# A change to a kernel

A Trainium2 kernel in Tile for eight cores. Each change is traced through the code before it is run; then its result is given, and at the end why.

## The inputs

From the reference program:

~~~python
kernel_name = 'mk_flamingo_gated_d1_seqx_r4_1e13eb'
~~~

The reference program's inputs, by name, type and shape, before any split over the cores:

~~~text
x: bfloat16 [2, 1024, 256]
ctx_1024: bfloat16 [2, 77, 256]
g_xattn: bfloat16 [1]
g_ffn: bfloat16 [1]
L0_xattn_Wq: bfloat16 [256, 512]
L0_xattn_Wk: bfloat16 [256, 512]
L0_xattn_Wv: bfloat16 [256, 512]
L0_xattn_Wo: bfloat16 [512, 256]
L0_xattn_bo: bfloat16 [256]
L0_ffn_w1: bfloat16 [1024, 256]
L0_ffn_b1: bfloat16 [1024]
L0_ffn_w2: bfloat16 [256, 1024]
L0_ffn_b2: bfloat16 [256]
~~~

## The kernel

This version passes the check below.

~~~python
from concourse import bass, mybir
from concourse.libnrt import PhysicalAddress, get_dma_mask_from_physical, logical_to_physical_core_id
BF = mybir.dt.bfloat16
F16 = mybir.dt.float16
F32 = mybir.dt.float32
I16 = mybir.dt.int16
I8 = mybir.dt.int8
U8 = mybir.dt.uint8
ALU = mybir.AluOpType
ACT = mybir.ActivationFunctionType
AX = mybir.AxisListType
ENG = mybir.EngineType
GROUPS = [list(range(8))]
EPS = 1e-5
N_ENG = 8
def input_shard_spec():
    return {
        "x": ("core_a", ("core_b", "hbm"), None),
        "ctx_1024": ("core_a", None, None),
        "L0_ffn_w1": (("core_a", "core_b", "hbm"), None),
        "L0_ffn_w2": (None, ("core_a", "core_b", "hbm")),
    }
def route_to_first(arm):
    rank = arm.logical % 8
    me = logical_to_physical_core_id(arm.logical % 128, arm.node_id_4 & 1, trn_type="TRN2")
    first = logical_to_physical_core_id((arm.logical - rank) % 128, arm.node_id_4 & 1, trn_type="TRN2")
    free = get_dma_mask_from_physical(me, first)
    engines = [e for e in range(16) if free >> e & 1][:N_ENG]
    assert len(engines) == N_ENG
    to = PhysicalAddress.from_phys(first)
    assert to.rid == arm.pa.rid
    return rank, to.pnc, arm.pa.rid, sum(1 << e for e in engines)
def kernel(tc, ins, outs):
    nc = tc.nc
    out = outs[0]
    x, ctx = ins["x"], ins["ctx_1024"]
    wq, wk, wv, wo = (ins["L0_xattn_" + n] for n in ("Wq", "Wk", "Wv", "Wo"))
    bo, w1, b1, w2, b2 = (ins[n] for n in ("L0_xattn_bo", "L0_ffn_w1", "L0_ffn_b1", "L0_ffn_w2", "L0_ffn_b2"))
    gx, gf = ins["g_xattn"], ins["g_ffn"]
    M, MP = 77, 80
    with (
        tc.tile_pool(name="sb", bufs=1) as sb,
        tc.tile_pool(name="ps", bufs=1, space=bass.MemoryType.PSUM) as ps,
    ):
        def T(shape, dt, name):
            return sb.tile(shape, dt, name=name)
        def B(bank, shape, dt, name):
            return ps.tile(shape, dt, name=name, tag=f"b{bank}")
        x_sb = T([128, 2, 256], BF, "x_sb")
        ctx_sb = T([M, 256], BF, "ctx_sb")
        wq_sb, wk_sb, wv_sb = (T([128, 2, 512], BF, n) for n in ("wq_sb", "wk_sb", "wv_sb"))
        wo_sb = T([128, 4, 256], BF, "wo_sb")
        w1_sb = T([128, 256], BF, "w1_sb")
        w2_sb = T([128, 2, 128], BF, "w2_sb")
        g_sb = T([128, 2], BF, "g_sb")
        b1_sb = T([8, 128], BF, "b1_sb")
        bo_sb = T([1, 256], BF, "bo_sb")
        b2_sb = T([128, 256], BF, "b2_sb")
        nc.sync.dma_start(out=x_sb[:], in_=x[0].rearrange("(p t) d -> p t d", t=2))
        nc.scalar.dma_start(out=ctx_sb[:], in_=ctx[0])
        nc.sync.dma_start(out=wk_sb[:], in_=wk.rearrange("(k p) i -> p k i", p=128))
        nc.scalar.preload_act_table_set("natural_log_exp_and_others")
        nc.sync.dma_start(out=wq_sb[:], in_=wq.rearrange("(k p) i -> p k i", p=128))
        nc.scalar.dma_start(out=w1_sb[:], in_=w1[:, :])
        nc.scalar.dma_start(out=w2_sb[:], in_=w2.rearrange("(t p) h -> p t h", p=128))
        nc.sync.dma_start(out=wv_sb[:], in_=wv.rearrange("(k p) i -> p k i", p=128))
        nc.sync.dma_start(out=g_sb[:, 0:1], in_=gx[None, :].broadcast_to([128, 1]))
        nc.sync.dma_start(out=g_sb[:, 1:2], in_=gf[None, :].broadcast_to([128, 1]))
        nc.sync.dma_start(out=wo_sb[:], in_=wo.rearrange("(k p) d -> p k d", p=128))
        nc.sync.dma_start(out=b1_sb[:], in_=b1.rearrange("(r f) -> r f", r=8))
        nc.sync.dma_start(out=bo_sb[:], in_=bo[None, :])
        nc.sync.dma_start(out=b2_sb[:], in_=b2[None, :].broadcast_to([128, 256]))
        ident = T([128, 128], BF, "ident")
        nc.gpsimd.memset(ident[:], 0.0)
        nc.gpsimd.affine_select(out=ident[:], in_=ident[:], pattern=[[-1, 128]], compare_op=ALU.not_equal, fill=1.0, base=0, channel_multiplier=1)
        onesb = T([128, 128], BF, "onesb")
        off16 = T([128, 128], F16, "off16")
        off_w = T([128, 1], F32, "off_w")
        eps_t = T([128, 1], F32, "eps_t")
        eps2_t = T([128, 1], F32, "eps2_t")
        kb = T([128, 4, 5, 32], BF, "kb")
        vb = T([128, 4, 5, 32], BF, "vb")
        bog = T([128, 256], BF, "bog")
        nc.vector.memset(onesb[:], 1.0)
        nc.vector.memset(eps_t[:], EPS)
        nc.vector.memset(eps2_t[:], EPS / 256.0)
        nc.vector.memset(kb[:], 0.0)
        nc.vector.memset(off16[:], -128.0)
        nc.vector.memset(off_w[:], -1152.0)
        nc.vector.memset(vb[:], 0.0)
        zero = T([128, 128], BF, "zero")
        nc.vector.memset(zero[:], 0.0)
        negi = T([128, 128], BF, "negi")
        nc.gpsimd.memset(negi[:], 0.0)
        nc.gpsimd.affine_select(out=negi[:], in_=negi[:], pattern=[[-1, 128]], compare_op=ALU.not_equal, fill=-1.0, base=0, channel_multiplier=1)
        ident16 = T([128, 128], F16, "ident16")
        nc.gpsimd.tensor_copy(ident16[:], ident[:])
        same = T([128, 8, 16], BF, "same")
        nc.gpsimd.affine_select(out=same[:], in_=onesb[:].rearrange("p (h j) -> p h j", h=8), pattern=[[-16, 8], [0, 16]], compare_op=ALU.is_ge, fill=0.0, base=0, channel_multiplier=1)
        nc.gpsimd.affine_select(out=same[:], in_=same[:], pattern=[[16, 8], [0, 16]], compare_op=ALU.is_ge, fill=0.0, base=15, channel_multiplier=-1)
        same4 = T([128, 8, 16], BF, "same4")
        nc.gpsimd.affine_select(out=same4[:], in_=same[:], pattern=[[16, 8], [0, 16]], compare_op=ALU.is_ge, fill=0.0, base=M - 65, channel_multiplier=-1)
        nc.gpsimd.memset(bog[:], 0.0)
        wa = T([128, 512], F16, "wa")
        xq = [T([128, 256], F16, f"xq{t}") for t in range(2)]
        hq = [T([128, 1024], BF, f"hq{t}") for t in range(2)]
        def low(ap, dt):
            return ap.bitcast(dt).rearrange("p (f two) -> p f two", two=2)[:, :, 0]
        nc.vector.memset(wa[:], 1024.0)
        for t in range(2):
            nc.gpsimd.memset(xq[t][:], 1024.0)
            nc.gpsimd.memset(hq[t][:], 128.0)
        wall = T([128, 8, 512], BF, "wall")
        yall = [T([128, 8, 256], BF, f"yall{t}") for t in range(2)]
        mine = T([128, 512], BF, "mine")
        y_sb = [yall[0][:, 0, :], T([128, 256], BF, "y_sb1")[:]]
        xn = [T([128, 256], BF, f"xn{t}") for t in range(2)]
        xnT = [T([128, 2, 128], BF, f"xnT{t}") for t in range(2)]
        qT = [T([128, 4, 128], BF, f"qT{t}") for t in range(2)]
        ctxT = T([128, 2, MP], BF, "ctxT")
        vw = T([128, 5, 256], BF, "vw")
        w1T = wall[:, :, 0:256].rearrange("p r (k o) -> p r k o", k=2)
        w2T = wall[:, :, 256:512]
        st = T([128, 2, 6], F32, "st")
        mv = T([128, 2, 2], F32, "mv")
        rs1 = T([128, 2], F32, "rs1")
        mx = [T([128, 8], BF, f"mx{t}") for t in range(2)]
        mxb = [T([128, 128], BF, f"mxb{t}") for t in range(2)]
        e = [T([128, 5, 128], BF, f"e{t}") for t in range(2)]
        pT = [T([128, 5, 128], BF, f"pT{t}") for t in range(2)]
        rl = [T([128, 128], F32, f"rl{t}") for t in range(2)]
        rr = [T([128, 128], BF, f"rr{t}") for t in range(2)]
        x2c = [T([128, 256], F32, f"x2c{t}") for t in range(2)]
        xqT = [T([128, 2, 128], BF, f"xqT{t}") for t in range(2)]
        mm = nc.tensor.matmul
        with (
            tc.collective(replica_groups=GROUPS, shared_outs=[wall[:], yall[0][:], yall[1][:]], sems=3) as cc,
            tc.manual_schedule(engines={ENG.PE, ENG.DVE, ENG.Activation, ENG.Pool}),
        ):
            def filler(bank, name):
                w = B(bank, [128, 512], F32, name)
                def fill(n, cols=128):
                    rhs = onesb[:].unsqueeze(1).broadcast_to([128, cols // 128, 128])
                    for _ in range(n):
                        mm(w[:, 0:cols], onesb[:], rhs, start=True, stop=True)
                return fill
            fill = filler(7, "warmA")
            fill(5, 512)
            vT_ps = B(6, [128, 4, 5, 16], F32, "vT_ps")
            mm(vT_ps[:].rearrange("p m c j -> p m (c j)"), zero[:], onesb[:, 0:80].unsqueeze(1).broadcast_to([128, 4, 80]), start=True, stop=False)
            nc.vector.bn_stats(st[:, 0, :], x_sb[:, 0, :])
            nc.vector.bn_aggr(mv[:, 0, :], st[:, 0, :])
            nc.vector.bn_stats(st[:, 1, :], x_sb[:, 1, :])
            nc.vector.bn_aggr(mv[:, 1, :], st[:, 1, :])
            ctxT_ps = B(1, [128, 2, MP], F32, "ctxT_ps")
            for k in range(2):
                mm(ctxT_ps[:, k, 0:M], ctx_sb[:, k * 128:(k + 1) * 128], ident[0:M, 0:M], start=k == 0, stop=False)
                mm(ctxT_ps[:, k, M:MP], ctx_sb[:, k * 128:(k + 1) * 128], ident[0:M, 0:MP - M], start=False, stop=k == 1)
            fill(5)
            tg = T([128, 2], F32, "tg")
            sf = T([128, 1], F32, "sf")
            nc.scalar.activation(rs1[:, 0:1], mv[:, 0, 1:2], ACT.Ln, bias=eps_t[:])
            nc.scalar.copy(ctxT[:], ctxT_ps[:])
            nc.scalar.activation(rs1[:, 0:1], rs1[:, 0:1], ACT.Exp, scale=-0.5)
            nc.vector.tensor_scalar(xn[0][:], x_sb[:, 0, :], mv[:, 0, 0:1], rs1[:, 0:1], ALU.subtract, ALU.mult)
            nc.scalar.activation(rs1[:, 1:2], mv[:, 1, 1:2], ACT.Ln, bias=eps_t[:])
            nc.scalar.activation(rs1[:, 1:2], rs1[:, 1:2], ACT.Exp, scale=-0.5)
            nc.vector.tensor_scalar(xn[1][:], x_sb[:, 1, :], mv[:, 1, 0:1], rs1[:, 1:2], ALU.subtract, ALU.mult)
            kT_ps = [B(0, [128, 3, 5, 16], F32, "kT_ps0"), B(1, [128, 1, 5, 16], F32, "kT_ps1")]
            def keys(m):
                for k in range(2):
                    mm(kT_ps[m // 3][:, m % 3], wk_sb[:, k, m * 128:(m + 1) * 128], ctxT[:, k, :], start=k == 0, stop=k == 1)
            xnT_ps = [None, None]
            def xn_T(t):
                xnT_ps[t] = B(2 + t, [128, 2, 128], BF, f"xnT_ps{t}")
                for k in range(2):
                    nc.tensor.transpose(xnT_ps[t][:, k, :], xn[t][:, k * 128:(k + 1) * 128], ident[:])
            keys(0)
            keys(1)
            keys(2)
            xn_T(0)
            keys(3)
            xn_T(1)
            nc.scalar.copy(kb[0:64, 0:3, :, 0:16], kT_ps[0][0:64])
            nc.vector.tensor_copy(xnT[0][:], xnT_ps[0][:])
            nc.scalar.copy(kb[64:128, 0:3, :, 16:32], kT_ps[0][64:128])
            nc.vector.tensor_copy(kb[0:64, 3:4, :, 0:16], kT_ps[1][0:64])
            nc.vector.tensor_copy(kb[64:128, 3:4, :, 16:32], kT_ps[1][64:128])
            nc.vector.tensor_copy(xnT[1][:], xnT_ps[1][:])
            nc.vector.tensor_scalar(low(wa[:, 0:256], U8), w1_sb[:], 64.0, 128.0, ALU.mult, ALU.add)
            nc.vector.tensor_scalar(low(wa[:, 256:512], U8), w2_sb[:].rearrange("p t h -> p (t h)"), 64.0, 128.0, ALU.mult, ALU.add)
            def queries(t, half):
                q_ps = B((4, 5, 3, 0)[2 * t + half], [128, 2, 128], F32, f"q_ps{t}{half}")
                for i in range(2):
                    m = 2 * half + i
                    for k in range(2):
                        mm(q_ps[:, i, :], wq_sb[:, k, m * 128:(m + 1) * 128], xnT[t][:, k], start=k == 0, stop=k == 1)
                if (t, half) != (0, 1):
                    nc.scalar.mul(qT[t][:, 2 * half:2 * half + 2, :], q_ps[:], 0.125)
                else:
                    nc.vector.tensor_scalar(qT[t][:, 2:4, :], q_ps[:], 0.125, None, ALU.mult)
            queries(0, 0)
            queries(0, 1)
            nc.scalar.activation(tg[:], g_sb[:], ACT.Exp, scale=2.0)
            queries(1, 0)
            wT_ps = B(7, [128, 512], F16, "wT_ps")
            for k in range(4):
                nc.tensor.transpose(wT_ps[:, k * 128:(k + 1) * 128], wa[:, k * 128:(k + 1) * 128], ident16[:])
            nc.scalar.activation(mine[:], wT_ps[:], ACT.Identity, bias=off_w[:])
            inc = cc.remote_dma_broadcast_einops(wall[:], mine[:], remote_sem=cc.sems[0], repeat="R p f -> S p R f")
            cc.wait_inc(cc.sems[0], inc, acquire=[wall[:]])
            s_bank = ((1, 2), (3, 0))
            s_ps = [[None, None], [None, None]]
            sT_ps = [None, None]
            def sT(t, c):
                return sT_ps[t][:, c, :] if c < 4 else sT4_ps[:, t, :]
            def scores(t, half):
                s_ps[t][half] = B(s_bank[t][half], [128, 2, 5, 2, 16], F32, f"s_ps{t}{half}")
                for i in range(2):
                    mm(s_ps[t][half][:, i], qT[t][:, 2 * half + i, :], kb[:, 2 * half + i].rearrange("p c z -> p (c z)"), start=True, stop=True)
            def scores_T(t):
                for c in range(5):
                    for m in range(4):
                        mm(sT(t, c)[32 * m:32 * m + 32], kb[:, m, c, :], qT[t][:, m, :], start=c in (0, 4), stop=False)
            def maxima_half(t, half):
                nc.vector.tensor_reduce(
                    mx[t][:, 4 * half:4 * half + 4].rearrange("p (m s) -> p m s", m=2),
                    s_ps[t][half][:].rearrange("p m c s j -> p m s c j"), axis=AX.XY, op=ALU.max)
            def spread_max(t):
                nc.vector.tensor_copy(mxb[t][:].rearrange("p (h j) -> p h j", h=8), mx[t][:].unsqueeze(2).broadcast_to([128, 8, 16]))
            def less_max(t):
                for c in (4, 0, 1, 2, 3):
                    mm(sT(t, c), mxb[t][:], negi[:], start=False, stop=c >= 3)
            def exps(t):
                nc.scalar.activation(e[t][:, 4, :], sT4_ps[:, t, :], ACT.Exp)
                nc.scalar.activation(e[t][:, 0:4, :], sT_ps[t][:], ACT.Exp)
            sm_ps = [None, None]
            def sums(t):
                sm_ps[t] = B((7, 0)[t], [128, 128], F32, f"sm_ps{t}")
                for i, c in enumerate((4, 0, 1, 2, 3)):
                    mm(sm_ps[t][:], (same if c < 4 else same4)[:].rearrange("p h j -> p (h j)"), e[t][:, c, :], start=i == 0, stop=i == 4)
            def log_sums(t):
                nc.scalar.activation(rl[t][:], sm_ps[t][:], ACT.Ln)
            def inv_sums(t):
                nc.scalar.activation(rr[t][:], rl[t][:], ACT.Exp, scale=-1.0)
            def normalise(t):
                nc.vector.tensor_tensor(pT[t][:], e[t][:], rr[t][:].unsqueeze(1).broadcast_to([128, 5, 128]), ALU.mult)
            b1a = T([128, 8], I16, "b1a")
            b1c = T([128, 8], BF, "b1c")
            b2a = T([128, 256], I8, "b2a")
            b2f = T([128, 256], F32, "b2f")
            sb2 = T([128, 1], F32, "sb2")
            scores(0, 0)
            queries(1, 1)
            scores(0, 1)
            for m in range(4):
                for k in range(2):
                    mm(vT_ps[:, m].rearrange("p c j -> p (c j)")[:, 0:M], wv_sb[:, k, m * 128:(m + 1) * 128], ctxT[:, k, 0:M], start=False, stop=m == 3 and k == 1)
            sT_ps[0] = B(4, [128, 4, 128], F32, "sT_ps0")
            sT4_ps = B(5, [128, 2, 128], F32, "sT4_ps")
            scores_T(0)
            scores(1, 0)
            scores(1, 1)
            maxima_half(0, 0)
            maxima_half(0, 1)
            nc.vector.tensor_scalar(tg[:], tg[:], 1.0, None, ALU.add)
            spread_max(0)
            nc.vector.reciprocal(tg[:], tg[:])
            nc.scalar.copy(vb[64:128, :, :, 16:32], vT_ps[64:128])
            nc.scalar.copy(vb[0:64, :, :, 0:16], vT_ps[0:64])
            less_max(0)
            exps(0)
            maxima_half(1, 0)
            nc.vector.tensor_scalar(tg[:], tg[:], -2.0, 1.0, ALU.mult, ALU.add)
            maxima_half(1, 1)
            spread_max(1)
            nc.gpsimd.tensor_scalar(b2a[:], b2_sb[:], 64.0, None, ALU.mult)
            nc.gpsimd.tensor_scalar(bog[0:1, :], bo_sb[:], tg[0:1, 0:1], None, ALU.mult)
            nc.gpsimd.tensor_scalar(sf[:], tg[:, 1:2], 1.0 / 1024.0, None, ALU.mult)
            nc.gpsimd.tensor_scalar(sb2[:], tg[:, 1:2], 1.0 / 64.0, None, ALU.mult)
            nc.gpsimd.tensor_scalar(b2f[:], b2a[:], sb2[:], None, ALU.mult)
            vw_ps = [B((2, 1, 3)[g], [128, 2, 256], F32, f"vw_ps{g}") for g in range(3)]
            def vw_group(g):
                cs = range(2 * g, min(2 * g + 2, 5))
                for i, c in enumerate(cs):
                    for m in range(4):
                        mm(vw_ps[g][32 * m:32 * m + 32, i, :], vb[:, m, c, :], wo_sb[:, m, :], start=i == 0, stop=c == cs[-1])
                n = len(cs)
                if g:
                    nc.vector.tensor_scalar(vw[:, 2 * g:2 * g + n, :], vw_ps[g][:, 0:n, :], tg[:, 0:1], None, ALU.mult)
                else:
                    nc.scalar.mul(vw[:, 2 * g:2 * g + n, :], vw_ps[g][:, 0:n, :], tg[:, 0:1])
            vw_group(0)
            vw_group(1)
            vw_group(2)
            sT_ps[1] = B(6, [128, 4, 128], F32, "sT_ps1")
            scores_T(1)
            sums(0)
            less_max(1)
            log_sums(0)
            inv_sums(0)
            exps(1)
            normalise(0)
            b1_ps = B(1, [128, 8], F32, "b1_ps")
            mm(b1_ps[:], b1_sb[:], ident[0:8, 0:8], start=True, stop=True)
            nc.vector.tensor_scalar(b1a[:], b1_ps[:], 64.0, 127.0, ALU.mult, ALU.min)
            nc.vector.tensor_scalar(b1c[:], b1a[:], -128.0, 16.0, ALU.max, ALU.mult)
            x2_ps = [B(4, [128, 256], F32, "x2_ps0"), B(6, [128, 256], F32, "x2_ps1")]
            st2 = [T([128, 6], F32, f"st2{t}") for t in range(2)]
            mv2 = [T([128, 2], F32, f"mv2{t}") for t in range(2)]
            rs2 = [T([128, 1], F32, f"rs2{t}") for t in range(2)]
            xc = [T([128, 256], F32, f"xc{t}") for t in range(2)]
            xqT_ps = [None, None]
            def x2_base(t):
                mm(x2_ps[t][:], ident[:], x_sb[:, t, :], start=True, stop=False)
                mm(x2_ps[t][:], onesb[:], bog[:], start=False, stop=False)
            def x2(t, lo=0, hi=5):
                for c in range(lo, hi):
                    mm(x2_ps[t][:], pT[t][:, c, :], vw[:, c, :], start=False, stop=c == 4)
            def ln2_stats(t):
                nc.vector.bn_stats(st2[t][:], x2_ps[t][:])
            def ln2_aggr(t):
                nc.vector.bn_aggr(mv2[t][:], st2[t][:])
                nc.scalar.activation(rs2[t][:], mv2[t][:, 1:2], ACT.Ln, bias=eps2_t[:], scale=1.0 / 256.0)
                nc.scalar.activation(rs2[t][:], rs2[t][:], ACT.Exp, scale=-0.5)
            def ln2_centre(t):
                nc.vector.tensor_scalar(xc[t][:], x2_ps[t][:], mv2[t][:, 0:1], None, ALU.subtract)
            def x2_keep(t):
                nc.scalar.copy(x2c[t][:], x2_ps[t][:])
            def quant(t):
                nc.vector.tensor_scalar(low(xq[t][:], U8), xc[t][:], rs2[t][:], 128.0, ALU.mult, ALU.add)
            def xqT_mm(t):
                xqT_ps[t] = B(2, [128, 2, 128], F16, f"xqT_ps{t}")
                for k in range(2):
                    nc.tensor.transpose(xqT_ps[t][:, k, :], xq[t][:, k * 128:(k + 1) * 128], ident16[:])
            def xqT_ev(t):
                nc.vector.tensor_scalar(xqT[t][:], xqT_ps[t][:], -1152.0, None, ALU.add)
            chunks = (((0, 2), (2, 5), (5, 8)), ((0, 3), (3, 6), (6, 8)))
            h_bank = ((0, 5, 1), (3, 7, 4))
            h_ps = [[None] * 3, [None] * 3]
            def bias1(t, *gs):
                for g in gs:
                    lo, hi = chunks[t][g]
                    h_ps[t][g] = B(h_bank[t][g], [128, hi - lo, 128], F32, f"h_ps{t}{g}")
                    mm(h_ps[t][g][:], ident[:], b1c[:, lo:hi].unsqueeze(2).broadcast_to([128, hi - lo, 128]), start=True, stop=False)
            def ffn1(t, g):
                lo, hi = chunks[t][g]
                for r in range(lo, hi):
                    for k in range(2):
                        mm(h_ps[t][g][:, r - lo, :], w1T[:, r, k, :], xqT[t][:, k, :], start=False, stop=r == hi - 1 and k == 1)
            def relu(t, g, eng=None):
                lo, hi = chunks[t][g]
                dst = low(hq[t][:, 128 * lo:128 * hi], I8)
                src = h_ps[t][g][:].rearrange("p r n -> p (r n)")
                if eng is None:
                    nc.scalar.activation(dst, src, ACT.Relu, scale=1.0 / 64.0)
                else:
                    eng.tensor_scalar(dst, src, 1.0 / 64.0, 0.0, ALU.mult, ALU.max)
            y_ps = [None, None]
            ws4 = T([128, 4, 256], F16, "ws4")
            ws2 = T([128, 2, 256], F16, "ws2")
            ws1 = T([128, 256], F16, "ws1")
            def less_offset(t):
                y_ps[t] = B((0, 6)[t], [128, 256], F32, f"y_ps{t}")
                mm(y_ps[t][:], off16[:], ws1[:], start=True, stop=False)
            def ffn2(t, g):
                for r in range(*chunks[t][g]):
                    mm(y_ps[t][:], hq[t][:, 128 * r:128 * r + 128], w2T[:, r, :], start=False, stop=r == 7)
            def x2c_bias(t):
                nc.gpsimd.tensor_tensor(x2c[t][:], x2c[t][:], b2f[:], ALU.add)
            def y_out(t):
                nc.vector.scalar_tensor_tensor(y_sb[t], y_ps[t][:], sf[:], x2c[t][:], ALU.mult, ALU.add)
            nc.vector.tensor_tensor(ws4[:], w2T[:, 0:4, :], w2T[:, 4:8, :], ALU.add)
            nc.gpsimd.tensor_tensor(ws2[:], ws4[:, 0:2, :], ws4[:, 2:4, :], ALU.add)
            nc.gpsimd.tensor_tensor(ws1[:], ws2[:, 0, :], ws2[:, 1, :], ALU.add)
            x2_base(0)
            x2(0)
            sums(1)
            log_sums(1)
            inv_sums(1)
            x2_base(1)
            bias1(0, 0, 1, 2)
            ln2_stats(0)
            ln2_aggr(0)
            ln2_centre(0)
            normalise(1)
            quant(0)
            x2_keep(0)
            x2c_bias(0)
            bias1(1, 0, 1)
            x2(1, 0, 1)
            xqT_mm(0)
            x2(1, 1, 5)
            xqT_ev(0)
            ln2_stats(1)
            ffn1(0, 0)
            ffn1(0, 1)
            ffn1(0, 2)
            relu(0, 0)
            ln2_aggr(1)
            ln2_centre(1)
            quant(1)
            relu(0, 1)
            relu(0, 2)
            x2_keep(1)
            x2c_bias(1)
            less_offset(0)
            ffn2(0, 0)
            bias1(1, 2)
            xqT_mm(1)
            xqT_ev(1)
            ffn2(0, 1)
            ffn2(0, 2)
            ffn1(1, 0)
            ffn1(1, 1)
            ffn1(1, 2)
            relu(1, 0)
            y_out(0)
            relu(1, 1, nc.vector)
            relu(1, 2)
            less_offset(1)
            ffn2(1, 0)
            ffn2(1, 1)
            ffn2(1, 2)
            y_out(1)
            outv = out[:, :, :].rearrange("b n d -> (b n) d").rearrange("(r p t) d -> t p r d", r=8, t=2)
            for t in range(2):
                for arm in tc.SwitchCoreId([ENG.Pool, ENG.SP], n=512):
                    rank, pnc, rid, mask = route_to_first(arm)
                    if rank:
                        cc.remote_dma(yall[t][:, rank, :], y_sb[t], remote_sem=cc.sems[1 + t], pid=pnc, routing_id=rid, dma_engine_mask=mask)
                    else:
                        if t:
                            nc.sync.dma_start(out=outv[t, :, 0, :], in_=y_sb[t])
                        cc.wait_inc(cc.sems[1 + t], 7 * N_ENG, acquire=[yall[t][:]])
                        nc.sync.dma_start(out=outv[t, :, t:8, :], in_=yall[t][:, t:8, :])
~~~

## The check

Each version is built for the chip and then run in the instruction-level simulator with its race detector on. The run must end, and the outputs must be finite and agree with the reference within bounds. A version can fail by a data race, a semaphore race, a deadlock, NaN or inf, wrong values, a read of memory that it has not written, or a refusal by the build. The simulator fills memory that was never written with NaN and refuses most reads of bytes that still belong to an earlier tile. Tile gives a tile its slot at its first write; tiles of one tag take their slots in the order in which the code first writes them, while other ready work may be reordered; a deadlock over slots is found when the kernel is built.

## Change 1, to the kernel above

~~~diff
--- before.py
+++ after.py
@@ -125,7 +125,6 @@
         mv = T([128, 2, 2], F32, "mv")
         rs1 = T([128, 2], F32, "rs1")
         mx = [T([128, 8], BF, f"mx{t}") for t in range(2)]
-        mxb = [T([128, 128], BF, f"mxb{t}") for t in range(2)]
         e = [T([128, 5, 128], BF, f"e{t}") for t in range(2)]
         pT = [T([128, 5, 128], BF, f"pT{t}") for t in range(2)]
         rl = [T([128, 128], F32, f"rl{t}") for t in range(2)]
@@ -189,18 +188,22 @@
             nc.vector.tensor_copy(xnT[1][:], xnT_ps[1][:])
             nc.vector.tensor_scalar(low(wa[:, 0:256], U8), w1_sb[:], 64.0, 128.0, ALU.mult, ALU.add)
             nc.vector.tensor_scalar(low(wa[:, 256:512], U8), w2_sb[:].rearrange("p t h -> p (t h)"), 64.0, 128.0, ALU.mult, ALU.add)
+            q_high = [None, None]
             def queries(t, half):
                 q_ps = B((4, 5, 3, 0)[2 * t + half], [128, 2, 128], F32, f"q_ps{t}{half}")
                 for i in range(2):
                     m = 2 * half + i
                     for k in range(2):
                         mm(q_ps[:, i, :], wq_sb[:, k, m * 128:(m + 1) * 128], xnT[t][:, k], start=k == 0, stop=k == 1)
-                if (t, half) != (0, 1):
+                if half == 0:
                     nc.scalar.mul(qT[t][:, 2 * half:2 * half + 2, :], q_ps[:], 0.125)
                 else:
-                    nc.vector.tensor_scalar(qT[t][:, 2:4, :], q_ps[:], 0.125, None, ALU.mult)
+                    q_high[t] = q_ps
+            def queries_high(t):
+                nc.vector.tensor_scalar(qT[t][:, 2:4, :], q_high[t][:], 0.125, None, ALU.mult)
             queries(0, 0)
             queries(0, 1)
+            queries_high(0)
             nc.scalar.activation(tg[:], g_sb[:], ACT.Exp, scale=2.0)
             queries(1, 0)
             wT_ps = B(7, [128, 512], F16, "wT_ps")
@@ -226,11 +229,9 @@
                 nc.vector.tensor_reduce(
                     mx[t][:, 4 * half:4 * half + 4].rearrange("p (m s) -> p m s", m=2),
                     s_ps[t][half][:].rearrange("p m c s j -> p m s c j"), axis=AX.XY, op=ALU.max)
-            def spread_max(t):
-                nc.vector.tensor_copy(mxb[t][:].rearrange("p (h j) -> p h j", h=8), mx[t][:].unsqueeze(2).broadcast_to([128, 8, 16]))
             def less_max(t):
                 for c in (4, 0, 1, 2, 3):
-                    mm(sT(t, c), mxb[t][:], negi[:], start=False, stop=c >= 3)
+                    mm(sT(t, c), mx[t][:].unsqueeze(2).broadcast_to([128, 8, 16]), negi[:], start=False, stop=c >= 3)
             def exps(t):
                 nc.scalar.activation(e[t][:, 4, :], sT4_ps[:, t, :], ACT.Exp)
                 nc.scalar.activation(e[t][:, 0:4, :], sT_ps[t][:], ACT.Exp)
@@ -244,7 +245,8 @@
             def inv_sums(t):
                 nc.scalar.activation(rr[t][:], rl[t][:], ACT.Exp, scale=-1.0)
             def normalise(t):
-                nc.vector.tensor_tensor(pT[t][:], e[t][:], rr[t][:].unsqueeze(1).broadcast_to([128, 5, 128]), ALU.mult)
+                for lo, hi in ((0, 2), (2, 5)):
+                    nc.vector.tensor_tensor(pT[t][:, lo:hi], e[t][:, lo:hi], rr[t][:].unsqueeze(1).broadcast_to([128, hi - lo, 128]), ALU.mult)
             b1a = T([128, 8], I16, "b1a")
             b1c = T([128, 8], BF, "b1c")
             b2a = T([128, 256], I8, "b2a")
@@ -259,21 +261,20 @@
             sT_ps[0] = B(4, [128, 4, 128], F32, "sT_ps0")
             sT4_ps = B(5, [128, 2, 128], F32, "sT4_ps")
             scores_T(0)
+            maxima_half(0, 0)
+            maxima_half(0, 1)
+            queries_high(1)
+            less_max(0)
             scores(1, 0)
             scores(1, 1)
-            maxima_half(0, 0)
-            maxima_half(0, 1)
             nc.vector.tensor_scalar(tg[:], tg[:], 1.0, None, ALU.add)
-            spread_max(0)
-            nc.vector.reciprocal(tg[:], tg[:])
             nc.scalar.copy(vb[64:128, :, :, 16:32], vT_ps[64:128])
             nc.scalar.copy(vb[0:64, :, :, 0:16], vT_ps[0:64])
-            less_max(0)
             exps(0)
+            nc.vector.reciprocal(tg[:], tg[:])
             maxima_half(1, 0)
             nc.vector.tensor_scalar(tg[:], tg[:], -2.0, 1.0, ALU.mult, ALU.add)
             maxima_half(1, 1)
-            spread_max(1)
             nc.gpsimd.tensor_scalar(b2a[:], b2_sb[:], 64.0, None, ALU.mult)
             nc.gpsimd.tensor_scalar(bog[0:1, :], bo_sb[:], tg[0:1, 0:1], None, ALU.mult)
             nc.gpsimd.tensor_scalar(sf[:], tg[:, 1:2], 1.0 / 1024.0, None, ALU.mult)
@@ -294,8 +295,8 @@
             vw_group(1)
             vw_group(2)
             sT_ps[1] = B(6, [128, 4, 128], F32, "sT_ps1")
+            sums(0)
             scores_T(1)
-            sums(0)
             less_max(1)
             log_sums(0)
             inv_sums(0)
@@ -334,6 +335,9 @@
                 for k in range(2):
                     nc.tensor.transpose(xqT_ps[t][:, k, :], xq[t][:, k * 128:(k + 1) * 128], ident16[:])
             def xqT_ev(t):
+                if t == 0:
+                    nc.scalar.activation(xqT[t][:], xqT_ps[t][:], ACT.Identity, bias=off_w[:])
+                    return
                 nc.vector.tensor_scalar(xqT[t][:], xqT_ps[t][:], -1152.0, None, ALU.add)
             chunks = (((0, 2), (2, 5), (5, 8)), ((0, 3), (3, 6), (6, 8)))
             h_bank = ((0, 5, 1), (3, 7, 4))
@@ -388,17 +392,17 @@
             x2_keep(0)
             x2c_bias(0)
             bias1(1, 0, 1)
-            x2(1, 0, 1)
+            x2(1, 0, 2)
             xqT_mm(0)
-            x2(1, 1, 5)
+            x2(1, 2, 5)
             xqT_ev(0)
             ln2_stats(1)
             ffn1(0, 0)
             ffn1(0, 1)
             ffn1(0, 2)
-            relu(0, 0)
             ln2_aggr(1)
             ln2_centre(1)
+            relu(0, 0)
             quant(1)
             relu(0, 1)
             relu(0, 2)
~~~

### Trace

1. The hunks, in order.
   - a: tile `mxb` (two of [128,128] BF) is dropped.
   - b: `q_high` is added. `queries` evicts half 0 on ScalarE; half 1 (banks 5 and 0) is left to `queries_high(t)` on VectorE, called for t=0 at once.
   - c: `spread_max` goes. `less_max` takes `mx[t][:].unsqueeze(2).broadcast_to([128, 8, 16])` as its stationary operand.
   - d: `normalise` is split into chunks (0,2) and (2,5).
   - e: `maxima_half(0,*)`, `queries_high(1)` and `less_max(0)` now precede `scores(1,*)`; `reciprocal` follows `exps(0)` in the text; both `spread_max` calls go.
   - f: `sums(0)` (bank 7) precedes `scores_T(1)` (banks 6 and 5).
   - g: `xqT_ev(0)` moves to ScalarE with `off_w`.
   - h: `x2(1,...)` is split at 2 instead of 1; `relu(0, 0)` follows `ln2_centre(1)`.

2. Hunk a. Does any line still name `mxb`? Its uses were `spread_max` and `less_max`; the first is deleted with both calls and the second is rewritten. SBUF use shrinks by 512 bytes per partition. Closed.

3. Hunk b, names and slots. For (0,1), `q_high[0] = q_ps` is set and `queries_high(0)` follows directly, so VectorE does the same work as before. For (1,1), `q_ps` is in bank 0 and its reader is issued after `maxima_half(0, 1)`. Does another b0 tile get its first write before that reader? The b0 sequence is kT_ps0, q_ps11, s_ps11, sm_ps1, h_ps00, y_ps0. Between q_ps11 and `queries_high(1)` PE writes banks 1, 2, 6, 4 and 5. `scores(1, 1)` is the first to want bank 0 again, and it stands after `queries_high(1)` in the text. The tile is therefore read before its successor is created.

4. Hunk b, coverage. `qT[1][:, 0:2]` comes from `nc.scalar.mul` in `queries(1, 0)`, and `qT[1][:, 2:4]` from `queries_high(1)`. Readers are `scores(1, 0)` (m 0,1), `scores(1, 1)` (m 2,3) and `scores_T(1)` (all four). Each comes after its writer in the text, so Tile orders them. VectorE may read PSUM, and the output is bf16 in SBUF. Legal.

5. Hunk c, values. The old copy wrote mxb[p, h, j] = mx[p, h], bf16 to bf16. The new operand presents the same 8 x 16 = 128 columns with steps 1 and 0: column 16h+j is mx[p, h]. With `negi` moving, out[16h+j, n] = -mx[n, h], exactly as before. `mx[t]` is filled by its two halves, 0:4 and 4:8, before each `less_max`. For t=0 both maxima stand above it; for t=1 both stand well above `less_max(1)`.

6. Hunk c, legality. Can a stationary operand carry a zero step and two free dims? It has 128 partitions and 128 columns, which is the full array. Dim 0 steps one row, and the later dims are element steps along the partition, which the Trainium skill's SBUF page gives as the operand's encoding: a start address with step/count pairs. Its TensorE page allows fast weight load for column steps from -1,023 to 1,024, a range that holds 0. The skill does not say whether the builder insists on a flat two-dim stationary AP. The printed code flattens `same` for this position, but gives three-dim APs only to moving operands and outputs. Nothing printed refuses the form, so it stays as a residual risk of a build refusal.

7. Hunk d. Chunks 0:2 and 2:5 cover all five columns, and the `rr` broadcast is [128,2,128] and then [128,3,128], matching `e` and `pT`. Both are plain SBUF bf16 operands starting at partition 0. No gap.

8. Hunk e, walked per engine.
   - PE: scores00 (bank 1), q11 (0), scores01 (2), vT (6), scores_T(0) (4 and 5), less_max(0), scores10 (3), scores11 (0), vw groups 0,1,2.
   - VectorE: maxima00, maxima01, q_high(1), tg+1, reciprocal, maxima10, tg*-2+1, maxima11, vw groups 1 and 2.
   - ScalarE: `mine`, the two vb copies, exps(0), vw group 0.

   Does PE wait on something behind itself? less_max(0) needs maxima00 and 01, which need scores00 and 01, earlier on PE. scores11 needs q_high(1), which needs q11, earlier on PE. scores10 needs bank 3 from the ScalarE eviction of q10, issued before `mine`. exps(0) needs less_max(0). maxima10 needs scores10, whose predecessors are all met. No cycle.

9. Hunk e, accumulation bits. `scores_T(0)` starts each quadrant of bank 4 at c=0 and of bank 5 at c=4, with m=0..3 giving partitions 0-31 through 96-127. `less_max(0)` then adds with `start=False` over columns whose bits those writes set. Moving the bank 3 and 0 scores after it touches neither bank. `scores_T(1)` starts bank 5 again at c=4 and clears bits there, but sT4's t=0 half is already complete, and only bits, not data, are cleared. Closed.

10. Hunk e, `tg`. The order is Exp, +1, reciprocal, then *-2+1: 1 - 2/(exp(2g)+1), the tanh. `maxima_half(1, 0)` between the last two writes mx[1] only. All Pool uses and the vw evictions follow in the text.

11. Hunk f. `sums(0)` wants bank 7, last held by wT_ps and read by `mine`, already on ScalarE's queue. It needs e[0] from exps(0), which precedes vw group 0's eviction. Does anything exps(0) needs sit after sums(0) on PE? No: less_max(0), the last PE work it needs, is earlier. `scores_T(1)` then takes bank 6 from vT_ps, freed by the vb copies. The bank 5 write against the exps(0) read of sT4 is now also behind sums(0). Then log_sums(0), inv_sums(0) and exps(1) run on ScalarE; exps(1) needs less_max(1), which follows without needing anything later.

12. Hunk g. `off_w` is an F32 [128,1] of -1152, memset early. The F16 PSUM source and BF SBUF result are the pattern of `mine`; the PSUM page lets ScalarE read any dtype there. Identity of x-1152 for f16 codes 1024..1279 gives integers -128..127, exact in bf16. Is Identity's table a concern? The ScalarE page says cheap functions sit in sets as filler, and any set load would be placed by the compiler. Values agree with the VectorE form.

13. Hunks g and h, order.
   - ScalarE: Ln/Exp(0), x2_keep(0), xqT_ev(0), Ln/Exp(1), relu00, relu01, relu02, x2_keep(1).
   - VectorE: stats0, aggr0, centre0, both normalise(1) chunks, quant0, stats1, aggr1, centre1, quant1, xqT_ev(1).
   - PE: x2(1, 0:2), xqT_mm(0), x2(1, 2:5), ffn1(0), less_offset(0).

   xqT_ev(0) waits for xqT_mm(0), which waits for quant0 and pT chunk 0. Ln(1) waits for stats1 after x2(1, 2:5), with no ScalarE work behind it needed. relu00 then frees bank 0 for less_offset(0). xqT_mm(1) takes bank 2 after xqT_ev(0). c=4 still closes bank 6 once, and chunks 0:2 and 2:5 sum to five. No cycle, no double count.

14. Weighing. Every moved read follows its writer, bank successions keep text order and the arithmetic is unchanged. The riskiest new access is the zero-step stationary read of `mx`; step 6 finds its encoding expressible, and step 5 its values equal to the old copy, written by `maxima_half` beforehand. The forecast is that the version passes, with a build refusal over that operand as the main alternative.

Verdict before the run: it passes the check (chance of passing: 84 in 100).

### Result

The version was refused by the build.

~~~text
AssertionError: matmul: the stationary operand (lhsT) lowers to [[8, 128], [1, 8], [0, 16]], which must be a [K, M] pattern with exactly one free dimension (got 3 dims including the partition dim); slice or rearrange lhsT so its free dims merge (the compiler back end: "RHS AP can only have one free dimension")
~~~

## Trying a fix

The message says that the stationary operand `lhsT` lowers to [[8, 128], [1, 8], [0, 16]] and must have one free dimension. Hunk c's `mx[t][:].unsqueeze(2).broadcast_to([128, 8, 16])` gives it: rows of 8 elements over 128 partitions, 8 maxima at step 1, each repeated 16 times at step 0. These dims cannot merge, since column 16h+j must read element h. Step 6 raised this only as a residual risk. The repair can supply 128 materialised columns per partition. Swapping the operands would put queries on the output's partitions, so a flat `mxb` filled before each `less_max` is used. One copy per `t`, after its second maximum, serves all five matmuls. The other stationary operands, `same` and `same4` included, already have one free dimension or merge.

~~~diff
--- before.py
+++ after.py
@@ -126,4 +126,5 @@
         rs1 = T([128, 2], F32, "rs1")
         mx = [T([128, 8], BF, f"mx{t}") for t in range(2)]
+        mxb = [T([128, 128], BF, f"mxb{t}") for t in range(2)]
         e = [T([128, 5, 128], BF, f"e{t}") for t in range(2)]
         pT = [T([128, 5, 128], BF, f"pT{t}") for t in range(2)]
@@ -230,7 +231,9 @@
                     mx[t][:, 4 * half:4 * half + 4].rearrange("p (m s) -> p m s", m=2),
                     s_ps[t][half][:].rearrange("p m c s j -> p m s c j"), axis=AX.XY, op=ALU.max)
+            def spread_max(t):
+                nc.vector.tensor_copy(mxb[t][:].rearrange("p (h j) -> p h j", h=8), mx[t][:].unsqueeze(2).broadcast_to([128, 8, 16]))
             def less_max(t):
                 for c in (4, 0, 1, 2, 3):
-                    mm(sT(t, c), mx[t][:].unsqueeze(2).broadcast_to([128, 8, 16]), negi[:], start=False, stop=c >= 3)
+                    mm(sT(t, c), mxb[t][:], negi[:], start=False, stop=c >= 3)
             def exps(t):
                 nc.scalar.activation(e[t][:, 4, :], sT4_ps[:, t, :], ACT.Exp)
@@ -264,4 +267,5 @@
             maxima_half(0, 0)
             maxima_half(0, 1)
+            spread_max(0)
             queries_high(1)
             less_max(0)
@@ -276,4 +280,5 @@
             nc.vector.tensor_scalar(tg[:], tg[:], -2.0, 1.0, ALU.mult, ALU.add)
             maxima_half(1, 1)
+            spread_max(1)
             nc.gpsimd.tensor_scalar(b2a[:], b2_sb[:], 64.0, None, ALU.mult)
             nc.gpsimd.tensor_scalar(bog[0:1, :], bo_sb[:], tg[0:1, 0:1], None, ALU.mult)
~~~

The operand becomes a flat [128, 128] tile, the form that passed before the change. Each copy follows both maxima of its `t` on VectorE and precedes its `less_max`, so no wait cycle arises: `less_max(0)` needs only scores issued earlier on TensorE. The two tiles add back 512 bytes per partition, which fitted before. The remaining risk is a second fault in the moved lines, such as a slot of bank 0 or 7, that the refusal hid; their orders appear sound. Chance of passing: 91 in 100.

The patched version passed the check.

The run confirms that a flat `mxb` removes the refusal; the patched version was not run on a chip. The patch cures the fault. It gives up the dropped `spread_max` and 512 bytes of saved space per partition. The copy could also go on Pool with `nc.gpsimd.tensor_copy`. "needs only scores issued earlier" is too narrow: `less_max(0)` also reads `mxb[0]` and `negi`. The other hunks passed together; none is proven alone.

## Why change 1 failed

The deciding rule comes from the build's message: a matmul's stationary operand is a [K, M] pattern with exactly one free dimension. Two free dims that both count above 1 merge only when the outer step equals the inner step times the inner count, and here that is 1 against 0 × 16 = 0. Before the change `spread_max` protected these lines: it wrote the repeats out as contiguous columns of `mxb`, so its view had one free dim.

On a chip. The build refuses this version, so no program exists and nothing reaches a chip.

The trace in hindsight. Step 6 went wrong. It asked the right question, whether a stationary operand can carry "a zero step and two free dims", and then let the general encoding and the fast-weight-load step range stand in for an answer; a pattern that can be encoded need not be one that the build takes for lhsT. It ended "Nothing printed refuses the form", and step 14 built the pass on it.

The printed code pointed the other way. `sums` writes `(same if c < 4 else same4)[:].rearrange("p h j -> p (h j)")` for its stationary operand, while among the matmul operands broadcast views such as `onesb[:, 0:80].unsqueeze(1).broadcast_to([128, 4, 80])` appear only as moving operands. Step 6 noticed the flattening but gave it little weight, and never tried whether the two free dims merge. Step 5's column values are right and did not bear on legality.

Step 3 has a slip that decides nothing: it lists bank 1 among PE's writes between `q_ps11` and `queries_high(1)`, but `scores(0, 0)` writes bank 1 before `queries(1, 1)`, so the banks are 2, 6, 4 and 5, as the order in step 8 shows. The patched version keeps the other hunks and passed, so the run showed no second fault behind the refusal.

To carry over. When a change gives a matmul's stationary operand a new view, such as a broadcast in place of a copied tile, write out its step/count pairs and check that the free dims merge into one; a repeat of each element with step 0 inside a step-1 dim does not.
